# A change to a kernel

A Trainium2 kernel in raw Bass. Each change is traced through the code before it is run; then its result is given, and at the end why.

## The inputs

The reference program's inputs, by name, type and shape:

~~~text
x: float32 [128, 32, 128]
ctx_1024: float32 [128, 257, 128]
mask_BxS2_bk0: bool [128, 257]
mask_Bx1x1xS2_if1: int32 [128, 1, 1, 257]
L0_xattn_g1: float32 [128]
L0_xattn_b1: float32 [128]
L0_xattn_g2: float32 [128]
L0_xattn_b2: float32 [128]
L0_xattn_Wq: float32 [128, 1024]
L0_xattn_Wkv: float32 [128, 2048]
L0_xattn_Wout: float32 [1024, 128]
L0_attn_W_in: float32 [128, 128]
L0_attn_b_in: float32 [128]
L0_attn_W_gate: float32 [128, 128]
L0_attn_b_gate: float32 [128]
L0_attn_forget_lambda: float32 [128]
L0_ffn_w_gate: float32 [384, 128]
L0_ffn_w_up: float32 [384, 128]
L0_ffn_w_down: float32 [128, 384]
L1_xattn_W_q: float32 [128, 128]
L1_xattn_b_q: float32 [128]
L1_xattn_W_k: float32 [128, 128]
L1_xattn_b_k: float32 [128]
L1_xattn_W_v: float32 [128, 128]
L1_xattn_b_v: float32 [128]
L1_xattn_W_o: float32 [128, 128]
L1_xattn_b_o: float32 [128]
L1_attn_W_qkv: float32 [128, 384]
L1_attn_b_qkv: float32 [384]
L1_attn_W_proj: float32 [128, 128]
L1_attn_b_proj: float32 [128]
L1_ffn_gate_w: float32 [16, 128]
L1_ffn_w_gate_up: float32 [16, 128, 128]
L1_ffn_w_down: float32 [16, 64, 128]
L1_ffn_shared_w_gate: float32 [352, 128]
L1_ffn_shared_w_up: float32 [352, 128]
L1_ffn_shared_w_down: float32 [128, 352]
L1_ffn_shared_gate_w: float32 [1, 128]
~~~

## The kernel

This version passes the check below. Parts that the changes do not touch are left out, as marked.

~~~python
from contextlib import ExitStack
import numpy as np
import concourse.bass as bass
from concourse import mybir
F32 = mybir.dt.float32
BF16 = mybir.dt.bfloat16
F32R = mybir.dt.float32r
U8 = mybir.dt.uint8
I32 = mybir.dt.int32
I16 = mybir.dt.int16
ALU = mybir.AluOpType
ACT = mybir.ActivationFunctionType
AX = mybir.AxisListType
ds = bass.ds
P = 128
B, L, D = 128, 32, 128
N_CTX = 257
TOK = B * L
TILES = TOK // P
BPT = P // L
CH = 512
CHUNKS = TOK // CH
H = 16
# ... lines 24 to 26 left out
HG = H // GROUPS
# ... lines 28 to 39 left out
E_N, E_FF = 16, 64
PAIRS = E_N // 2
SH_FF = 352
SH_BLOCKS = [(0, 128), (128, 128), (256, 96)]
# ... lines 44 to 48 left out
def tile_stats(k, t):
    return k.nc.vector.bn_stats(k.stats[:, ds(t, 1), :], k.x[:, ds(t * D, D)])
def ln_stats(k, stack, name, extra=None, sync=None, gpsimd=None):
# ... lines 52 to 59 left out
    with nc.Block() as block:
        @block.vector
        def _(dve):
            if extra is not None:
                nc.vector.bn_stats(stats[:, TILES, :], extra).then_inc(chain, 1)
                dve.wait_ge(chain, 1)
            first = int(extra is not None)
# ... lines 67 to 69 left out
            dve.wait_ge(chain, first + 3)
            nc.vector.tensor_scalar(mean[:], mean_sum[:], 0.5, None, ALU.mult).then_inc(chain, 1)
            nc.vector.scalar_tensor_tensor(mean_diff[:], mean_diff[:], 0.25, mean_diff[:], ALU.mult, ALU.mult).then_inc(chain, 1)
            dve.wait_ge(chain, first + 5)
            nc.vector.scalar_tensor_tensor(var[:], var[:], 1.0 / D, mean_diff[:], ALU.mult, ALU.add).then_inc(chain, 1)
            dve.wait_ge(chain, first + 6)
# ... lines 76 to 87 left out
            if extra is not None:
                nc.vector.tensor_tensor(inner[:], rstd[:], rstd[:], ALU.mult).then_inc(chain, 1)
                dve.wait_ge(chain, first + 11)
                nc.vector.tensor_tensor(var[:], var[:], inner[:], ALU.mult).then_inc(chain, 1)
                dve.wait_ge(chain, first + 12)
                rsqrt(twice, 2, first + 12)
                nc.vector.tensor_tensor(twice[:], twice[:], rstd[:], ALU.mult).then_inc(chain, 1)
                dve.wait_ge(chain, first + 17)
        @block.scalar
        def _(act):
            for n, root in enumerate((rstd,) if extra is None else (rstd, twice)):
# ... lines 99 to 105 left out
def layer_norm_T(k, name, yT):
    nc = k.nc
    with ExitStack() as stack:
# ... lines 109 to 111 left out
        z_ready, turned, copied = k.sem(f"{name}_z_ready"), k.sem(f"{name}_turned"), k.sem(f"{name}_copied")
        with nc.Block() as block:
            @block.vector
            def _(dve):
                with dve.Fori(0, CHUNKS // 4) as g:
# ... lines 117 to 125 left out
            def _(pe):
                pe.sem_inc(turned, 2)
                with pe.Fori(0, CHUNKS // 4) as g:
                    for i in range(4):
                        c, u = g * 4 + i, i % 2
                        pe.wait_ge(z_ready, c + 1)
                        pe.wait_ge(copied, c + 1)
# ... lines 133 to 136 left out
            def _(act):
                act.sem_inc(copied, 2)
                with act.Fori(0, CHUNKS // 4) as g:
                    for i in range(4):
                        c, u = g * 4 + i, i % 2
                        act.wait_ge(turned, c + 3)
                        nc.scalar.activation(yT[:, ds(c * CH, CH)], bank[u][:], ACT.Copy).then_inc(copied, 1)
                act.wait_ge(copied, CHUNKS + 2)
def ln_parts(k, stack, name):
    nc = k.nc
    tile = lambda part: stack.enter_context(nc.sbuf_tensor(f"{name}_{part}", [P, TILES], F32))
    mean, rstd, mean_sum, mean_diff, var, var_eps, inv, error = (tile(part) for part in (
        "mean", "rstd", "mean_sum", "mean_diff", "var", "var_eps", "inv", "error"))
    chain, inv_ready, root_ready = k.sem(f"{name}_chain"), k.sem(f"{name}_inv_ready"), k.sem(f"{name}_root_ready")
    def norm_chain(dve, meanwhile=None):
        stats = k.stats[:, 0:TILES]
# ... lines 153 to 177 left out
def key_order(cols, kt):
    return cols.rearrange("p (j t c) -> p t c j", j=KEY_STEP, t=2)[:, kt]
def setup(k, io):
# ... lines 181 to 183 left out
    k.x = sb("x", [P, TILES * D])
    k.stats = sb("stats", [P, TILES + 1, 6])
# ... lines 186 to 190 left out
    k.head_of_feature = sb("head_of_feature", [P, H])
    k.head_in_group4 = sb("head_in_group4", [P, BPT * HG])
    k.group_of_feature = sb("group_of_feature", [GROUPS, P])
    k.batch_in_tile = sb("batch_in_tile", [P, BPT])
    k.fenwick = sb("fenwick", [P, L])
    k.rank = sb("rank", [P, E_N])
    k.own_value = sb("own_value", [P, D])
    k.ctx_tail = sb("ctx_tail", [B, D])
    k.g1, k.b1, k.g2, k.b2 = (sb(n, [P, D]) for n in ("g1", "b1", "g2", "b2"))
    k.bo, k.bproj = sb("bo", [P, D]), sb("bproj", [P, D])
    k.w_in, k.w_gate = sb("w_inT", [P, P]), sb("w_gateT", [P, P])
    k.wq1, k.wk1, k.wv1, k.wo1 = (sb(n, [P, P]) for n in ("wq1T", "wk1T", "wv1T", "wo1T"))
    k.wqkv, k.wproj = sb("wqkv", [P, 3 * D]), sb("wproj", [P, D])
    k.f_gate, k.f_up, k.f_down = sb("f_gateT", [P, FF0]), sb("f_upT", [P, FF0]), sb("f_downT", [P, FB0, P])
    k.router = sb("router", [P, E_N + 1])
    k.sh_gate, k.sh_up, k.sh_down = sb("sh_gateT", [P, SH_FF]), sb("sh_upT", [P, SH_FF]), sb("sh_downT", [P, 3, D])
    ROWS = 12
    k.cols = sb("cols", [P, ROWS])
    (k.b_in, k.b_gate, k.lam, k.bq1, k.bk1, k.bv1, k.bq2, k.bk2, k.bv2, k.g2c, k.b2c, k.shg) = (
        k.cols[:, j:j + 1] for j in range(ROWS))
    k.xattn0_weights = ExitStack()
    k.A, k.U = (k.xattn0_weights.enter_context(nc.sbuf_tensor(n, [P, H, P], F32)) for n in ("A", "U"))
    with ExitStack() as stack:
        tb = lambda name, shape, dt=F32: stack.enter_context(nc.sbuf_tensor(name, shape, dt))
        rows = tb("rows", [ROWS, D])
        wq0, wkv0, wout0 = tb("wq0", [P, H * DH0]), tb("wkv0", [P, 2 * H * DH0]), tb("wout0", [P, H // 2, D])
        wqT, wkT, wvT = (tb(n, [P, H // 2, P]) for n in ("wq0T", "wk0T", "wv0T"))
        sq = tb("square_weights", [P, 6, P])
        fg, fu, fd = tb("fg", [P, FB0, D]), tb("fu", [P, FB0, D]), tb("fd", [P, FB0, P])
        shg, shu, shd = tb("shg", [P, 3, D]), tb("shu", [P, 3, D]), tb("shd", [P, SH_FF])
        rt = tb("rt", [E_N, D])
        shrow = tb("shrow", [P, P])
        m0, m1 = tb("m0", [B, N_CTX], U8), tb("m1", [B, N_CTX], I32)
        m0b, m1b = tb("m0b", [B, N_CTX], BF16), tb("m1b", [B, N_CTX], BF16)
# ... lines 225 to 269 stand in the diff
        half = lambda t, h: t[DH0 * (h % 2):DH0 * (h % 2 + 1), h // 2, :]
        products = []
        for h in (0, 1, 8, 9):
# ... lines 273 to 279 stand in the diff
        for a, t in ((shg, k.sh_gate), (shu, k.sh_up)):
            for j, (r, m) in enumerate(SH_BLOCKS):
                later_turns.append((t[:, r:r + m].unsqueeze(1), [a[0:m, j, :]]))
        for j, (r, m) in enumerate(SH_BLOCKS):
            later_turns.append((k.sh_down[0:m, j:j + 1, :], [shd[:, r:r + m]]))
        first_product, first_later = len(turns), len(turns) + len(products)
        quant_from = first_later + len(later_turns)
        later_turns.append((k.f_gate[:].rearrange("p (j o) -> p j o", j=FB0), [fg[:, j, :] for j in range(FB0)]))
        later_turns.append((k.f_up[:].rearrange("p (j o) -> p j o", j=FB0), [fu[:, j, :] for j in range(FB0)]))
        later_turns.append((k.f_down[:], [fd[:, j, :] for j in range(FB0)]))
        groups = turns + products + later_turns
        def filled(n):
            dst, srcs = groups[n]
            m = r = P
            if not first_product <= n < first_later:
                m, r = srcs[0].shape[1], srcs[0].shape[0]
            return dst, ps[n % 4][0:m, 0:len(srcs) * r].rearrange("p (n r) -> p n r", r=r)
# ... lines 297 to 316 stand in the diff
                nc.gpsimd.memset(k.minus_rne[:], -RNE)
                nc.gpsimd.memset(k.zero[:], 0.0)
                nc.gpsimd.memset(k.tiny[:], 1e-6).then_inc(consts_ready, 1)
# ... lines 320 to 342 stand in the diff
                    nc.vector.tensor_reduce(qs[:, j, 0, :], blocks(w[:]), AX.X, ALU.max, apply_absolute_value=True)\
                        .then_inc(quant, 1)
                dve.wait_ge(quant, 3)
                nc.vector.tensor_scalar(qs[:, :, 0, :], qs[:, :, 0, :], 1.0 / 7.0, 1e-12, ALU.mult, ALU.max).then_inc(quant, 1)
                dve.wait_ge(quant, 4)
                nc.vector.reciprocal(qs[:, :, 1, :], qs[:, :, 0, :]).then_inc(quant, 1)
                dve.wait_ge(quant, 5)
                flat = lambda a, j: a[:, j, :].rearrange("p (n e) -> p n e", e=WBLK)
                for j, w in enumerate((fg, fu, fd)):
                    nc.vector.tensor_tensor(flat(qt, j), blocks(w[:]), spread(qs[:, j, 1, :]), ALU.mult).then_inc(quant, 1)
                dve.wait_ge(quant, 8)
                nc.vector.tensor_scalar(qt[:], qt[:], RNE, -RNE, ALU.add, ALU.add).then_inc(quant, 1)
# ... lines 355 to 381 stand in the diff
                        pe.wait_ge(copied, n - 3)
                    if first_product <= n < first_later:
                        for j, (lhsT, rhs) in enumerate(srcs):
                            last = nc.tensor.matmul(ps[n % 4][:, j * P:(j + 1) * P], lhsT, rhs, start=True, stop=True)
                    else:
                        m, r = srcs[0].shape[1], srcs[0].shape[0]
                        for j, src in enumerate(srcs):
                            last = nc.tensor.transpose(ps[n % 4][0:m, j * r:(j + 1) * r], src, k.ident[0:r, 0:r])
                    last.then_inc(turned, 1)
def wait(eng, sem, count):
    if not isinstance(count, int) or count > 0:
        eng.wait_ge(sem, count)
def wait_apart(k, eng, sem, count):
    eng.wait_ge(sem, count)
    eng.sem_inc(k.passed, 1)
def run_steps(eng, step, lead, lag=0, rest=8, **place):
    for s in range(-lead, 8):
        step(s // 8, s % 8)
    with eng.bass.Fori(1, (B - rest) // 8, engines=[eng.engine], **place) as g:
        for j in range(8):
            step(g, j)
    for s in range(B - rest, B + lag):
        step(s // 8, s % 8)
def live(g, j, ahead, n=B):
    return not isinstance(g, int) or 0 <= 8 * g + j + ahead < n
def xattn0(k, io):
    nc = k.nc
    with ExitStack() as stack:
        k.latT = stack.enter_context(nc.sbuf_tensor("latT", [P, TOK], F32))
        k.tailT = stack.enter_context(nc.sbuf_tensor("tailT", [P, B], F32))
        sb = lambda name, shape, dt=F32: stack.enter_context(nc.sbuf_tensor(name, shape, dt))
        psum = lambda name: stack.enter_context(nc.psum_tensor(name, [P, CH], F32))
        sem = k.sem
# ... lines 415 to 421 left out
        kept = sb("a_kept", [P, 2, BPT, N_CTX], BF16)
        bias = sb("a_bias", [P, 8, KEYS0])
        qT = sb("a_qT", [P, 2, 2, BPT, H, L], F32R)
# ... lines 425 to 430 left out
        oT = sb("a_oT", [P, H, P])
# ... lines 432 to 438 left out
        stats_ready, mv_ready, var_ready, rstd_ready = sem("a_stats_ready"), sem("a_mv_ready"), sem("a_var_ready"), sem("a_rstd_ready")
# ... lines 440 to 452 left out
        offset = sb("lat_offset", [P, TILES])
        bank, tail_ps = [out_ps[:, u] for u in range(2)], score_ps[0][:, 0:P]
        z2_ready, z2_act, lat_turned, lat_copied, offset_ready = (
            sem(f"lat_{n}") for n in ("z2_ready", "z2_act", "turned", "copied", "offset_ready"))
        lat_scaled, affine_ready, stored = sem("lat_scaled"), sem("lat_affine_ready"), [sem(f"lat_stored{u}") for u in range(2)]
        tail_z, tail_scaled, tail_turned, tail_copied, tail_stored = (
            sem(f"ctx_tail_{n}") for n in ("z", "scaled", "turned", "copied", "stored"))
        wide4 = lambda a: a[:].unsqueeze(1).broadcast_to([P, 4, D])
# ... lines 461 to 469 left out
        def load_raw(sp, g, j):
            sp.dma_start(raw[:, j % 4], io["ctx_1024"][ds(g * 8 + j, 1), 0:2 * P, :].rearrange(
                "b (p t) d -> p (b t) d", t=2)).then_inc(raw_loaded[j % 4], 16)
        def load_kept(sp, t, u):
            sp.dma_start(kept[:, u], k.keep0[ds(t * BPT, BPT), :].unsqueeze(0).broadcast_to([P, BPT, N_CTX])).then_inc(kept_loaded[u], 16)
# ... lines 475 to 478 left out
        def clear(pool):
# ... lines 480 to 482 left out
            for half in (HI, LO):
                nc.gpsimd.tensor_copy(xnT[:, half, :, KEYS0:], k.zero[:].unsqueeze(1).broadcast_to([P, 8, even(KEYS0) - KEYS0]))
            nc.gpsimd.memset(bias[:, :, 2 * P:2 * P + L], 0.0).then_inc(zeroed, 1)
        mean, root, twice = ln_stats(k, stack, "lat_ln", k.ctx_tail[:], first_loads, clear)
        with nc.Block() as block:
            @block.sync
            def _(sp):
                def spread_prob(g, j):
# ... lines 491 to 493 left out
                    for i in range(4):
                        heads = slice(i * L, (i + 1) * L)
                        sp.dma_start(probT[:, n, i].rearrange("p t q -> p (t q)"),
                                     blocks[heads, n].rearrange("c r t g l -> c r (t g l)")).then_inc(probT_loaded[n], 16)
                def step(g, j):
# ... lines 499 to 507 left out
                    if b == 3 and live(g, j, 8):
                        rows = slice(4 * u, 4 * u + 4)
                        batches = ds((t + 2) * BPT, BPT)
                        latents = k.lat_dram[ds((t + 2) * P, P), :].rearrange("(b l) d -> l b d", l=L)
                        for first in (0, P // 2):
                            for r in range(2):
                                sp.dma_start(tail[first + r:first + P // 2:KEY_STEP, rows, :], latents[r * (L // 2):(r + 1) * (L // 2)])\
# ... lines 515 to 530 left out
            def _(pool):
                spread = lambda a: a[:].unsqueeze(1).broadcast_to([P, 2, D])
                def step(g, j):
                    s, t, u, b = g * 8 + j, tile_of(g, j), j // 4, j % 4
                    if live(g, j, 6):
                        n, par = (j + 6) % 8, j % 2
                        pool.wait_ge(z_ready, s + 7)
                        nc.gpsimd.tensor_tensor(xn[:, n], z[:, par], spread(k.g1), ALU.mult).then_inc(scaled, 1)
                        pool.wait_ge(scaled, s + 7)
                        nc.gpsimd.tensor_tensor(xn[:, n], xn[:, n], spread(k.b1), ALU.add).then_inc(xn_ready, 1)
# ... lines 541 to 565 left out
                nc.gpsimd.tensor_tensor(last_row[:, 0, :], last_row[:, 0, :], k.g1[:], ALU.mult).then_inc(tail_scaled, 1)
                pool.wait_ge(tail_scaled, 1)
                nc.gpsimd.tensor_tensor(last_row[:, 1, :], last_row[:, 0, :], k.b1[:], ALU.add).then_inc(tail_scaled, 1)
                for c in range(CHUNKS):
                    pool.wait_ge(lat_scaled, c + 1)
                    nc.gpsimd.tensor_tensor(lat[:, c % 2], lat[:, c % 2], wide4(k.b2), ALU.add).then_inc(affine_ready, 1)
# ... lines 572 to 576 left out
            def _(dve):
                def mask(g, j, grp):
# ... lines 579 to 599 left out
                def step(g, j):
# ... lines 601 to 606 left out
                    if live(g, j, 7):
# ... lines 608 to 611 left out
                        last.then_inc(stats_ready, 1)
# ... lines 613 to 620 left out
                    if live(g, j, 7):
                        par = (j + 1) % 2
                        wait_apart(k, dve, stats_ready, s + 8)
# ... lines 624 to 643 left out
                    if b == 0 and live(g, j, -1):
                        wait_apart(k, dve, x_added, t)
                        tile_stats(k, t - 1).then_inc(x_stats_ready, 1)
                nc.vector.scalar_tensor_tensor(offset[:], mean[:, 0:TILES], -1.0, twice[:, 0:TILES], ALU.mult, ALU.mult).then_inc(offset_ready, 1)
# ... lines 648 to 650 left out
                for c in range(CHUNKS):
# ... lines 652 to 661 left out
                    nc.vector.tensor_tensor(lat[:, u], z2[:, u], wide4(k.g2), ALU.mult).then_inc(lat_scaled, 1)
# ... lines 663 to 668 left out
                dve.wait_ge(x_stats_ready, TILES)
            @block.scalar
            def _(act):
# ... lines 672 to 676 left out
                def normalise(g, j):
                    act.wait_ge(rinv_ready, g * 8 + j + 3)
                    for grp in range(GROUPS):
                        part = prob[:, j % 2, grp, 0:KEYS0]
# ... lines 681 to 725 left out
            def _(pe):
# ... lines 727 to 746 left out
                def tail_values(g, j):
                    if j % 4 == 0:
                        pe.wait_ge(tail_loaded[j // 4], (g + 1) * 80)
                    for half in range(2):
                        part = slice(half * (P // 2), (half + 1) * (P // 2))
# ... lines 752 to 761 left out
                def step(g, j):
# ... lines 763 to 769 left out
                    if b == 0 and live(g, j, -1):
                        pe.wait_ge(oT_ready, s)
                        wait(pe, xnT_ready, s + 5 if live(g, j, 4) else B)
# ... lines 773 to 806 left out
def rglru0(k, io):
    nc = k.nc
    PAIR = 2 * CH
    with ExitStack() as stack:
        sb = lambda name, shape: stack.enter_context(nc.sbuf_tensor(name, shape, F32))
        psum = lambda name: stack.enter_context(nc.psum_tensor(name, [P, CH], F32))
        sem = k.sem
# ... lines 814 to 826 left out
        z_ready, turned, copied, gates_done, in_read, gates_read = (
            sem(f"r_{n}") for n in ("z_ready", "turned", "copied", "gates_done", "in_read", "gates_read"))
# ... lines 829 to 831 left out
        with nc.Block() as block:
            @block.vector
            def _(dve):
# ... lines 835 to 883 left out
                def copy(c):
                    dve.wait_ge(turned, c + 1)
                    nc.vector.tensor_copy(chunk(yT, c), ln_ps[c % 2][:]).then_inc(copied, 1)
# ... lines 887 to 987 left out
            def _(pool):
                def drive(c):
                    pool.wait_ge(copied, c + 1)
                    pool.wait_ge(rooted, c + 1)
                    nc.gpsimd.tensor_tensor(chunk(beta, c), chunk(beta, c), chunk(yT, c), ALU.mult).then_inc(drive_ready, 1)
                def clear(c):
                    pool.wait_ge(squared, c // 2 + 1)
                    nc.gpsimd.tensor_copy(chunk(alpha, c).rearrange("p (b l) -> p b l", l=L)[:, :, 0:1],
                                          k.zero[:].unsqueeze(1).broadcast_to([P, CH // L, 1])).then_inc(cleared, 1)
# ... lines 997 to 1003 left out
            def _(pe):
                def turn(c):
                    pe.wait_ge(z_ready, c + 1)
                    wait(pe, copied, c - 1)
# ... lines 1008 to 1010 left out
                def gates(c):
                    pe.wait_ge(copied, c + 1)
# ... lines 1013 to 1043 left out
def ffn0(k, io):
    nc = k.nc
    W = 2 * CH
    ITEMS = FB0 * TOK // W
    SLOTS = 3
    SIG = 192.0
    SIG_MAX = SIG + 65535.0 / 65536
    with ExitStack() as stack:
        sb = lambda name, shape, dt=F32: stack.enter_context(nc.sbuf_tensor(f"f_{name}", shape, dt))
        psum = lambda name: stack.enter_context(nc.psum_tensor(f"f_{name}", [P, CH], F32))
        sem = lambda name: k.sem(f"f_{name}")
# ... lines 1055 to 1057 left out
        part = sb("part", [P, SLOTS, W])
        rows = sb("rows", [P, 2, P])
# ... lines 1060 to 1086 left out
        copied = {"up": sem("up_copied"), "gate": sem("gate_copied")}
# ... lines 1088 to 1102 left out
        with nc.Block() as block:
            @block.scalar
            def _(act):
# ... lines 1106 to 1120 left out
                def sigmoid(n):
                    wait(act, gs_ready, n - SLOTS + 1)
                    act.wait_ge(g_scaled, n + 1)
                    nc.scalar.activation(part[:, n % SLOTS, :], low(item(all_gate, n)), ACT.Sigmoid, scale=step_of(UG, 1)).then_inc(sig_ready, 1)
# ... lines 1125 to 1150 left out
                for c in range(CHUNKS):
                    if c + 1 < CHUNKS:
                        upper_half(c + 1)
                    for n, t, ps, w in sides:
                        for j in range(FB0):
                            act.wait_ge(done[n], c * FB0 + j + 1)
                            nc.scalar.activation(chunk(t[:, j], c), ps[j][:], ACT.Copy, scale=step_of(Y)).then_inc(copied[n], 1)
# ... lines 1158 to 1181 left out
            def _(pool):
# ... lines 1183 to 1185 left out
                for c in range(1, CHUNKS):
                    pool.wait_ge(y_hi, c + 1)
                    nc.gpsimd.tensor_tensor(chunk(yT, c), chunk(yT, c), k.minus_rne[:].broadcast_to([P, CH]), ALU.add).then_inc(y_clean, 1)
# ... lines 1189 to 1192 left out
            def _(dve):
# ... lines 1194 to 1224 left out
                def find_scale(i, maxima, factor=None):
# ... lines 1226 to 1228 left out
                    nc.vector.tensor_copy(rows[:, 0:n], q[:, 0].unsqueeze(2).broadcast_to([P, n, P])).then_inc(ready, 1)
# ... lines 1230 to 1247 left out
                def max_side(i, c):
                    n, t, ps, w = sides[i]
                    dve.wait_ge(copied[n], (c + 1) * FB0)
# ... lines 1251 to 1334 left out
            def _(pe):
# ... lines 1336 to 1348 left out
                def products(c):
# ... lines 1350 to 1354 left out
                    for n, t, ps, w in sides:
                        for j in range(FB0):
                            wait(pe, copied[n], (c - 1) * FB0 + j + 1)
# ... lines 1358 to 1381 left out
def xattn1(k, io):
    nc = k.nc
    sem = k.sem
    with ExitStack() as stack:
# ... lines 1386 to 1394 left out
        projected, copied, tail_loaded, tail_turned, tail_ready, v_copied, v_stored, bv_ready, bv_done, bo_ready, k_copied = (
            sem(f"b_pre_{n}") for n in ("projected", "copied", "tail_loaded", "tail_turned", "tail_ready",
# ... lines 1397 to 1422 left out
        kept_loaded, v_rows_loaded = ([sem(f"b_{n}_loaded{u}") for u in range(2)] for n in ("kept", "v_rows"))
# ... lines 1424 to 1438 left out
        with nc.Block() as block:
            @block.sync
            def _(sp):
# ... lines 1442 to 1470 left out
                sp.dma_start(tail[:], io["ctx_1024"][:, N_CTX - 1, :]).then_inc(tail_loaded, 16)
# ... lines 1472 to 1481 left out
            def _(pool):
                def keys(t, u, loads):
                    slots = slice(4 * u, 4 * u + 4)
                    wait_apart(k, pool, kept_loaded[u], loads * 16)
                    nc.gpsimd.tensor_scalar(bias[:, slots, :], kept[:, u], NEG0, -NEG0, ALU.mult, ALU.add)
                    pool.wait_ge(k_copied, 1)
                    nc.gpsimd.tensor_copy(kT[:, slots, N_CTX - 1:N_CTX], k_tail[:, ds(t * BPT, BPT)].unsqueeze(2)).then_inc(keys_ready, 1)
                def queries(t, u):
                    pool.wait_ge(copied, t // 4 + 1 if isinstance(t, int) else CHUNKS)
# ... lines 1491 to 1494 left out
                def step(g, j):
                    s, t, u, b = g * 8 + j, tile_of(g, j), j // 4, j % 4
                    if live(g, j, 1):
                        pool.wait_ge(rinv_ready, s + 2)
                        wait(pool, out_ready, s)
                        nc.gpsimd.tensor_tensor(weight[:, (j + 1) % 2].rearrange("p (g f) -> p g f", g=GROUPS),
                                                k.own_value[:].rearrange("p (g f) -> p g f", g=GROUPS),
                                                rinv[:, (j + 1) % 8, :].unsqueeze(2).broadcast_to([P, GROUPS, L]), ALU.mult).then_inc(weight_ready, 1)
                    if live(g, j, 4):
                        n, rows = (j + 4) % 4, (j + 4) // 4 % 2
                        if n == 0:
                            pool.wait_ge(v_rows_loaded[rows], (g + (j + 4) // 8 + 1) * 16)
                        pool.wait_ge(exped, (s + 5) * 4)
                        nc.gpsimd.tensor_tensor(last_part[:, (j + 4) % 8].rearrange("p (g f) -> p g f", g=GROUPS),
                                                v_rows[:, rows, n].rearrange("p (g f) -> p g f", g=GROUPS),
                                                prob[:, n, :, N_CTX - 1:N_CTX].broadcast_to([P, GROUPS, L]), ALU.mult).then_inc(last_ready, 1)
# ... lines 1511 to 1516 left out
                    if b == 2 and live(g, j, 0):
# ... lines 1518 to 1520 left out
                        nc.gpsimd.tensor_tensor(xt, xt, k.bo[:], ALU.add).then_inc(biased, 1)
# ... lines 1522 to 1525 left out
            def _(dve):
                def mask(g, j, grp):
# ... lines 1528 to 1544 left out
                def step(g, j):
# ... lines 1546 to 1557 left out
                    if b == 0 and live(g, j, -1):
# ... lines 1559 to 1563 left out
                        tile_stats(k, t - 1).then_inc(x_stats_ready, 1)
# ... lines 1565 to 1570 left out
                nc.vector.tensor_copy(bv[:], k.bv1.broadcast_to([P, P])).then_inc(bv_ready, 1)
                for c in range(CHUNKS):
# ... lines 1573 to 1581 left out
                    if c == 6:
# ... lines 1583 to 1585 left out
                        nc.vector.tensor_tensor(k.bo[:], bv_ps, k.bo[:], ALU.add).then_inc(bo_ready, 1)
                run_steps(dve, step, LEAD, LAG, REST)
                dve.wait_ge(x_stats_ready, TILES)
            @block.scalar
            def _(act):
# ... lines 1591 to 1612 left out
                def step(g, j):
# ... lines 1614 to 1616 left out
                    if live(g, j, 7) or live(g, j, 0):
                        first = W0 if live(g, j, 0) else C0
                        end = C0 + 2 * P if live(g, j, 7) else C0
                        act.wait_ge(in_turned, s + 8)
                        nc.scalar.activation(turned_in[:, (j + 7) % 8, first:end], in_ps[:, first:end], ACT.Copy).then_inc(in_copied, 1)
# ... lines 1622 to 1624 left out
                def queries(c):
                    act.wait_ge(projected, c + 1)
                    nc.scalar.activation(q_all[:, c * CH:(c + 1) * CH], q_ps[c % 2][:], ACT.Identity, bias=k.bq1).then_inc(copied, 1)
# ... lines 1628 to 1639 left out
            def _(pe):
                def score(g, j):
# ... lines 1642 to 1649 left out
                    for grp in range(GROUPS):
                        rows = slice(grp * 32, grp * 32 + 32)
                        last = nc.tensor.matmul(score_ps[grp][:, 0:N_CTX], qbd[rows, tile, n], kT[rows, (j + 5) % 8, :], start=True, stop=True)
                    last.then_inc(scored, 1)
                def values(g, j, kt):
                    if kt == 0:
                        pe.wait_ge(probT_loaded[pair_slot(j)], pair_loads(g, j))
                    for grp in range(GROUPS):
                        rows = slice(grp * 32, grp * 32 + 32)
# ... lines 1659 to 1704 left out
                def queries(c):
                    pe.wait_ge(ln_copied, c + 1)
                    wait(pe, copied, c - 1)
# ... lines 1708 to 1728 left out
                pe.wait_ge(copied, CHUNKS)
# ... lines 1730 to 1740 left out
def attn1(k, io):
    nc = k.nc
    sem = k.sem
    POOL_HEADS = 12
    split, loads = moe_weights(k, io)
    with ExitStack() as stack:
# ... lines 1747 to 1771 left out
        with nc.Block() as block:
            @block.sync
            def _(sp):
                for target, source in loads:
                    sp.dma_start(target(w_raw), source).then_inc(w_loaded, 16)
                sp.wait_ge(w_loaded, 16 * len(loads))
            @block.gpsimd
            def _(pool):
                def step(g, u):
# ... lines 1781 to 1790 left out
                    if live_tile(g, u, 4):
                        xt = k.x[:, ds((t + 4) * D, D)]
                        wait(pool, z_ready, t + 5)
                        nc.gpsimd.tensor_tensor(xt, xt, k.bproj[:], ALU.add).then_inc(biased, 1)
# ... lines 1795 to 1800 left out
            def _(dve):
                def step(g, u):
# ... lines 1803 to 1820 left out
                    if live_tile(g, u, 3):
                        dve.wait_ge(v_done, t + 4)
                        nc.vector.tensor_tensor(v[:, (u + 3) % 4], v_ps[:].rearrange("p (b d) -> p b d", d=D),
                                                k.own_value[:].unsqueeze(1).broadcast_to([P, BPT, D]), ALU.mult).then_inc(v_ready, 1)
                    if live_tile(g, u, -2):
                        wait_apart(k, dve, x_added, t - 1)
                        tile_stats(k, t - 2).then_inc(x_stats_ready, 1)
# ... lines 1828 to 1840 left out
                def mask_rows():
                    nc.vector.tensor_copy(query_row[:].rearrange("p (b l) -> p b l", l=L),
                                          k.ident[0:L, 0:L].unsqueeze(1).broadcast_to([L, BPT, L])).then_inc(rows_ready, 1)
                    nc.vector.tensor_copy(mask_row[:], k.fenwick[0:L, :].unsqueeze(1).broadcast_to([L, H, L])).then_inc(rows_ready, 1)
                norm_chain(dve, mask_rows)
                run_tiles(dve, step, LEAD, LAG)
                dve.wait_ge(x_stats_ready, TILES)
            @block.scalar
            def _(act):
                def step(g, u):
# ... lines 1851 to 1881 left out
                    if isinstance(g, int) and (-1 <= t < 4 or TILES - 8 <= t < TILES - 3):
                        n = t + 1 if t < 4 else t - (TILES - 8) + 5
                        act.wait_ge(w_loaded, 16 * len(loads))
# ... lines 1885 to 1888 left out
            def _(pe):
                def step(g, u):
# ... lines 1891 to 1895 left out
                    if live_tile(g, u, 1):
# ... lines 1897 to 1903 left out
                        for b in range(BPT):
                            rows = slice(b * L, (b + 1) * L)
# ... lines 1906 to 1908 left out
                    if live_tile(g, u, -2):
                        pe.wait_ge(oT_ready, t - 1)
                        nc.tensor.matmul(proj_ps[:, D:2 * D], oT[:], k.wproj[:], start=True, stop=True).then_inc(proj_done, 1)
# ... lines 1912 to 1917 left out
                    if live_tile(g, u, 3):
# ... lines 1919 to 1922 left out
                        nc.tensor.matmul(qk_ps[:, P:2 * P], k.wqkv[:, D:2 * D], y[:, n, :, 0, :], start=True, stop=True).then_inc(qk_done, 1)
# ... lines 1924 to 1932 left out
                    if live_tile(g, u, 0):
# ... lines 1934 to 1936 left out
                        for grp in range(GROUPS):
                            for b in range(BPT):
                                rows = slice(b * L, (b + 1) * L)
                                cols = slice(grp * HG * DH1, (grp + 1) * HG * DH1)
# ... lines 1941 to 1947 left out
        last = nc.tensor.matmul(out, w(a), x(b), start=(start and n == 0), stop=(stop and n == len(PASSES) - 1))
    return last
def moe_weights(k, io):
# ... lines 1951 to 1954 left out
    last = SH_BLOCKS[2][1]
# ... lines 1956 to 1965 left out
    loads = [(lambda raw: per_expert(raw, 0), gate_up[:, :, 0:E_FF]), (lambda raw: per_expert(raw, 1), gate_up[:, :, E_FF:2 * E_FF]),
             (lambda raw: raw[:, 2, :].rearrange("p (n d) -> p n d", d=D), io["L1_ffn_w_down"].rearrange("(p e) f d -> (e f) p d", e=2))]
    return split, loads
def moe1(k, io):
    nc = k.nc
    sem = k.sem
    SHARED = len(SH_BLOCKS)
# ... lines 1973 to 1978 left out
    with ExitStack() as stack:
# ... lines 1980 to 1985 left out
        rest, marked, first, second = (sb(f"m_{n}", [P, TILES, E_N]) for n in ("rest", "marked", "first", "second"))
# ... lines 1987 to 1999 left out
        z_act, z_dve, z_turned, copied, y_hi, y_lo, routed, gathered, offset_ready, comb_zeroed = (
            sem(f"m_{n}") for n in ("z_act", "z_dve", "z_turned", "copied", "y_hi", "y_lo", "routed", "gathered", "offset_ready", "comb_zeroed"))
        chain, exped, comb_turned = ([sem(f"m_{n}{part}") for part in range(2)] for n in ("chain", "exped", "comb_turned"))
# ... lines 2003 to 2010 left out
        rows = lambda j: SH_BLOCKS[j][1] if j < SHARED else P
# ... lines 2012 to 2038 left out
        with nc.Block() as block:
            @block.sync
            def _(sp):
                def store_weights(part):
                    tiles = tiles_of(part)
                    sp.wait_ge(comb_turned[part], 1)
                    for i in range(BPT):
                        sp.dma_start(k.comb_dram[i, :, tiles.start * L:tiles.stop * L],
                                     combT[i * L:i * L + COLS, tiles, :].rearrange("e t l -> e (t l)")).then_inc(comb_stored, 16)
# ... lines 2048 to 2079 left out
            def _(pe):
# ... lines 2081 to 2087 left out
                def route(c):
                    pe.wait_ge(copied, c + 1)
# ... lines 2090 to 2142 left out
            def _(act):
# ... lines 2144 to 2158 left out
                def exps(part):
                    tiles = tiles_of(part)
                    act.wait_ge(chain[part], 12)
                    nc.scalar.activation(powers[:, 0, tiles], gap[:, tiles], ACT.Exp)
                    nc.scalar.activation(powers[:, 1, tiles], logits[:, tiles, E_N], ACT.Exp, scale=-1.0).then_inc(exped[part], 1)
# ... lines 2164 to 2174 left out
                for c in range(CHUNKS):
                    act.wait_ge(z_turned, c + 1)
                    wait(act, routed, c - 1)
                    nc.scalar.activation(yT[:, c % 2, :], ln_ps[c % 2][:], ACT.Copy).then_inc(copied, 1)
# ... lines 2179 to 2197 left out
            def _(dve):
# ... lines 2199 to 2205 left out
                def low_half(c):
                    dve.wait_ge(y_hi, c + 1)
                    cols = slice(c * CH, (c + 1) * CH)
# ... lines 2209 to 2214 left out
                def route(part, op):
                    tiles = tiles_of(part)
# ... lines 2217 to 2221 left out
                    if op == 0:
                        dve.wait_ge(gathered, AHEAD if part == 0 else CHUNKS)
                    else:
                        dve.wait_ge(chain[part], op)
# ... lines 2226 to 2239 left out
                    if op == 12:
                        dve.wait_ge(exped[part], 1)
# ... lines 2242 to 2258 left out
                def turn_weights(part):
                    tiles = tiles_of(part)
# ... lines 2261 to 2319 left out
def build(nc, io, out):
# ... lines 2321 to 2325 left out
    def sem(name):
        k.in_use.append(nc.alloc_semaphore(name=name))
        return k.in_use[-1]
    k.sem = sem
# ... lines 2330 to 2345 left out
def constants():
# ... lines 2347 to 2352 left out
    c["c_batch_in_tile"] = (p[:, None] // L == np.arange(BPT)).astype(np.float32)
    fenwick = np.zeros((L, L), bool)
# ... lines 2355 to 2364 left out
    c["c_fenwick"] = np.tile(np.where(fenwick, 0.0, -NEG0), (HG, 1)).astype(np.float32)
    c["c_rank"] = np.tile(E_N - np.arange(E_N), (P, 1)).astype(np.float32)
    return c
def kernel(**inputs):
# ... lines 2369 to 2373 left out
    arrays, io = {}, {}
    for name, a in {**inputs, **constants()}.items():
# ... lines 2376 to 2379 left out
        io[name] = nc.dram_tensor(f"in_{name}", a.shape, _mybir.dt.from_np(a.dtype), kind="ExternalInput").ap()
# ... lines 2381 to 2384 left out
~~~

## The check

Each version is built for the chip and then run in the instruction-level simulator with its race detector on. The run must end, and the outputs must be finite and agree with the reference within bounds. A version can fail by a data race, a semaphore race, a deadlock, NaN or inf, wrong values, a read of memory that it has not written, or a refusal by the build. The simulator fills memory that was never written with NaN and refuses most reads of bytes that still belong to an earlier tile.

## Change 1, to the kernel above

~~~diff
--- before.py
+++ after.py
@@ -225,45 +225,42 @@
         qs = tb("qs", [P, 3, 2, FB0 * D // WBLK])
         qt = tb("qt", [P, 3, FB0 * D])
         ps = [stack.enter_context(nc.psum_tensor(f"setup_ps{j}", [P, CH], F32)) for j in range(4)]
-        first_loaded, loaded, pool_loaded, x_loaded = k.sem("first_weights_loaded"), k.sem("weights_loaded"), k.sem("weights_loaded_pool"), k.sem("x_loaded")
+        wq_loaded, wkv_loaded, wout_loaded, ffn_loaded, mask_loaded, turned_loaded, loaded, pool_loaded = (
+            k.sem(f"{n}_loaded") for n in ("wq", "wkv", "wout", "ffn_weights", "mask", "turned_weights", "constants", "constants_pool"))
+        XPART = TILES // 4
+        x_loaded = [k.sem(f"x_loaded{part}") for part in range(4)]
         ident_ready, consts_ready = k.sem("ident_ready"), k.sem("consts_ready")
         quant, quant_ready = k.sem("quant_chain"), k.sem("weights_quantised")
         turned, copied = k.sem("weights_turned"), k.sem("weights_copied")
         stats_ready = k.sem("x_stats_ready")
         rows_ready, mask_ready, mask_stored = k.sem("shared_gate_column"), k.sem("mask_ready"), k.sem("mask_stored")
-        first = [(wkv0[:], io["L0_xattn_Wkv"]), (wq0[:], io["L0_xattn_Wq"]),
-                 (wout0[:], io["L0_xattn_Wout"].rearrange("(p r) d -> r p d", r=P))]
-        loads = [
+        row = lambda ap: ap.rearrange("(a d) -> a d", a=1)
+        from_dram = lambda n: row(io[n]).broadcast_to([P, D])
+        act_turned = [(sq[:, j, :], io[n]) for j, n in enumerate(
+            ("L0_attn_W_in", "L0_attn_W_gate", "L1_xattn_W_q", "L1_xattn_W_k", "L1_xattn_W_v", "L1_xattn_W_o"))]
+        act_turned.append((rt[:], io["L1_ffn_gate_w"]))
+        sync_turned = [(shd[:], io["L1_ffn_shared_w_down"])]
+        for a, n in ((shg, "L1_ffn_shared_w_gate"), (shu, "L1_ffn_shared_w_up")):
+            sync_turned.append((a[:, 0:2, :], io[n][0:2 * P, :].rearrange("(j p) d -> p j d", p=P)))
+            sync_turned.append((a[0:SH_BLOCKS[2][1], 2, :], io[n][2 * P:2 * P + SH_BLOCKS[2][1], :]))
+        for j, n in enumerate(("L0_attn_b_in", "L0_attn_b_gate", "L0_attn_forget_lambda", "L1_xattn_b_q", "L1_xattn_b_k", "L1_xattn_b_v")):
+            sync_turned.append((rows[j:j + 1, :], row(io[n])))
+        sync_turned.append((rows[6:9, :], io["L1_attn_b_qkv"].rearrange("(a d) -> a d", a=3)))
+        sync_turned.append((rows[9:10, :], row(io["L0_xattn_g2"])))
+        sync_turned.append((rows[10:11, :], row(io["L0_xattn_b2"])))
+        sync_turned.append((rows[11:12, :], io["L1_ffn_shared_gate_w"]))
+        masks = [(m0[:], io["mask_BxS2_bk0"].bitcast(U8).rearrange("(b s) -> b s", b=B)), (m1[:], io["mask_Bx1x1xS2_if1"].rearrange("b o u s -> b (o u s)"))]
+        by_pool = [(k.ctx_tail[:], io["ctx_1024"][:, N_CTX - 1, :]), (k.g1[:], from_dram("L0_xattn_g1")), (k.b1[:], from_dram("L0_xattn_b1")),
+                   (k.batch_in_tile[:], io["c_batch_in_tile"]), (k.rank[:], io["c_rank"])]
+        by_sync = [
+            (k.g2[:], from_dram("L0_xattn_g2")), (k.b2[:], from_dram("L0_xattn_b2")),
+            (k.wqkv[:], io["L1_attn_W_qkv"]), (k.wproj[:], io["L1_attn_W_proj"]),
             (k.head_of_feature[:], io["c_head_of_feature"]), (k.head_in_group4[:], io["c_head_in_group4"]),
-            (k.group_of_feature[:], io["c_group_of_feature"]),
-            (k.batch_in_tile[:], io["c_batch_in_tile"]), (k.fenwick[:], io["c_fenwick"]),
-            (k.rank[:], io["c_rank"]),
+            (k.group_of_feature[:], io["c_group_of_feature"]), (k.fenwick[:], io["c_fenwick"]),
             (k.own_value[:], io["c_own_value"]),
-            (k.ctx_tail[:], io["ctx_1024"][:, N_CTX - 1, :]),
-            (k.wqkv[:], io["L1_attn_W_qkv"]), (k.wproj[:], io["L1_attn_W_proj"]),
-            (fg[:], io["L0_ffn_w_gate"].rearrange("(j p) d -> p j d", p=P)),
-            (fu[:], io["L0_ffn_w_up"].rearrange("(j p) d -> p j d", p=P)),
-            (fd[:].rearrange("p j d -> p (j d)"), io["L0_ffn_w_down"]),
-            (shd[:], io["L1_ffn_shared_w_down"]), (rt[:], io["L1_ffn_gate_w"]),
-            (m0[:], io["mask_BxS2_bk0"].bitcast(U8).rearrange("(b s) -> b s", b=B)), (m1[:], io["mask_Bx1x1xS2_if1"].rearrange("b o u s -> b (o u s)")),
+            (k.bo[:], from_dram("L1_xattn_b_o")), (k.bproj[:], from_dram("L1_attn_b_proj")),
         ]
-        for j, n in enumerate(("L0_attn_W_in", "L0_attn_W_gate", "L1_xattn_W_q", "L1_xattn_W_k", "L1_xattn_W_v", "L1_xattn_W_o")):
-            loads.append((sq[:, j, :], io[n]))
-        for a, n in ((shg, "L1_ffn_shared_w_gate"), (shu, "L1_ffn_shared_w_up")):
-            for j, (r, m) in enumerate(SH_BLOCKS):
-                loads.append((a[0:m, j, :], io[n][r:r + m, :]))
-        row = lambda ap: ap.rearrange("(a d) -> a d", a=1)
-        for n, a in (("L0_xattn_g1", k.g1), ("L0_xattn_b1", k.b1), ("L0_xattn_g2", k.g2), ("L0_xattn_b2", k.b2),
-                     ("L1_xattn_b_o", k.bo), ("L1_attn_b_proj", k.bproj)):
-            loads.append((a[:], row(io[n]).broadcast_to([P, D])))
-        for j, n in enumerate(("L0_attn_b_in", "L0_attn_b_gate", "L0_attn_forget_lambda", "L1_xattn_b_q", "L1_xattn_b_k", "L1_xattn_b_v")):
-            first.append((rows[j:j + 1, :], row(io[n])))
-        first.append((rows[6:9, :], io["L1_attn_b_qkv"].rearrange("(a d) -> a d", a=3)))
-        first.append((rows[9:10, :], row(io["L0_xattn_g2"])))
-        first.append((rows[10:11, :], row(io["L0_xattn_b2"])))
-        first.append((rows[11:12, :], io["L1_ffn_shared_gate_w"]))
-        by_sync, by_pool = loads[0::4] + loads[1::4] + loads[2::4], loads[3::4]
-        turns = [(k.cols[:].unsqueeze(1), [rows[:]])]
+        turns = []
         for w, base, t in ((wq0, 0, wqT), (wkv0, 0, wkT), (wkv0, H * DH0, wvT)):
             for h in range(0, H // 2, 4):
                 turns.append((t[:, h:h + 4, :], [w[:, base + (h + j) * P:base + (h + j + 1) * P] for j in range(4)]))
@@ -273,7 +270,7 @@
             heads = range(h, h + 8, 2)
             products.append((k.A[:, h:h + 7:2, :], [(half(wqT, i), half(wkT, i)) for i in heads]))
             products.append((k.U[:, h:h + 7:2, :], [(half(wvT, i), half(wout0, i)) for i in heads]))
-        later_turns = []
+        later_turns = [(k.cols[:].unsqueeze(1), [rows[:]])]
         for j, a in enumerate((k.w_in, k.w_gate, k.wq1, k.wk1, k.wv1, k.wo1)):
             later_turns.append((a[:].unsqueeze(1), [sq[:, j, :]]))
         later_turns.append((k.router[:, 0:E_N].unsqueeze(1), [rt[:]]))
@@ -297,20 +294,30 @@
         with nc.Block() as block:
             @block.sync
             def _(sp):
-                sp.dma_start(k.x[:].rearrange("p (t d) -> p t d", d=D),
-                             io["x"].rearrange("(t b) l d -> (b l) t d", b=BPT)).then_inc(x_loaded, 16)
-                for dst, src in first[1::2]:
-                    sp.dma_start(dst, src).then_inc(first_loaded, 16)
+                def load_x(part):
+                    tiles = slice(part * XPART, (part + 1) * XPART)
+                    sp.dma_start(k.x[:].rearrange("p (t d) -> p t d", d=D)[:, tiles, :],
+                                 io["x"].rearrange("(t b) l d -> (b l) t d", b=BPT)[:, tiles, :]).then_inc(x_loaded[part], 16)
+                sp.dma_start(wq0[:], io["L0_xattn_Wq"]).then_inc(wq_loaded, 16)
+                load_x(0)
+                load_x(1)
+                for w, n in ((fg, "L0_ffn_w_gate"), (fu, "L0_ffn_w_up")):
+                    sp.dma_start(w[:], io[n].rearrange("(j p) d -> p j d", p=P)).then_inc(ffn_loaded, 16)
+                sp.dma_start(fd[:].rearrange("p j d -> p (j d)"), io["L0_ffn_w_down"]).then_inc(ffn_loaded, 16)
+                for dst, src in sync_turned:
+                    sp.dma_start(dst, src).then_inc(turned_loaded, 16)
+                load_x(2)
+                load_x(3)
                 for dst, src in by_sync:
                     sp.dma_start(dst, src).then_inc(loaded, 16)
                 sp.wait_ge(mask_ready, 2)
                 sp.dma_start(k.keep0, m0b[:]).then_inc(mask_stored, 16)
                 sp.dma_start(k.keep1, m1b[:]).then_inc(mask_stored, 16)
+                sp.wait_ge(loaded, 16 * len(by_sync))
+                sp.wait_ge(pool_loaded, 16 * len(by_pool))
                 sp.wait_ge(mask_stored, 32)
             @block.gpsimd
             def _(pool):
-                for dst, src in by_pool:
-                    pool.dma_start(dst, src).then_inc(pool_loaded, 16)
                 nc.gpsimd.memset(k.ident[:], 0.0).then_inc(ident_ready, 1)
                 nc.gpsimd.memset(k.minus_half[:], -0.5)
                 nc.gpsimd.memset(k.rne[:], RNE)
@@ -320,23 +327,28 @@
                 pool.wait_ge(ident_ready, 1)
                 nc.gpsimd.affine_select(out=k.ident[:], in_=k.ident[:], compare_op=ALU.not_equal, fill=1.0, base=0,
                                         pattern=[[-1, P]], channel_multiplier=1).then_inc(ident_ready, 1)
+                for dst, src in masks:
+                    pool.dma_start(dst, src).then_inc(mask_loaded, 16)
+                for dst, src in by_pool:
+                    pool.dma_start(dst, src).then_inc(pool_loaded, 16)
                 pool.wait_ge(ident_ready, 2)
                 pool.wait_ge(consts_ready, 1)
             @block.vector
             def _(dve):
-                dve.wait_ge(x_loaded, 16)
-                with dve.Fori(0, TILES // 4) as g:
-                    for j in range(4):
-                        last = tile_stats(k, g * 4 + j)
+                def stats_of(part):
+                    dve.wait_ge(x_loaded[part], 16)
+                    for t in range(part * XPART, (part + 1) * XPART):
+                        last = tile_stats(k, t)
                     last.then_inc(stats_ready, 1)
-                dve.wait_ge(stats_ready, TILES // 4)
-                dve.wait_ge(loaded, 16 * len(by_sync))
-                dve.wait_ge(pool_loaded, 16 * len(by_pool))
+                stats_of(0)
+                stats_of(1)
+                dve.wait_ge(mask_loaded, 16 * len(masks))
                 nc.vector.tensor_copy(m0b[:, 0:2 * P].rearrange("b (r c) -> b c r", c=L), m0[:, 0:2 * P].rearrange("b (c r) -> b c r", c=L))
                 nc.vector.tensor_copy(m0b[:, 2 * P:N_CTX], m0[:, 2 * P:N_CTX]).then_inc(mask_ready, 1)
                 nc.vector.tensor_scalar(m1b[:, 0:2 * P].rearrange("b (r c) -> b c r", c=L), m1[:, 0:2 * P].rearrange("b (c r) -> b c r", c=L),
                                         0.0, None, ALU.not_equal)
                 nc.vector.tensor_scalar(m1b[:, 2 * P:N_CTX], m1[:, 2 * P:N_CTX], 0.0, None, ALU.not_equal).then_inc(mask_ready, 1)
+                dve.wait_ge(ffn_loaded, 48)
                 blocks = lambda a: a.rearrange("p j (n e) -> p (j n) e", e=WBLK)
                 spread = lambda a: a.unsqueeze(2).broadcast_to([P, FB0 * D // WBLK, WBLK])
                 for j, w in enumerate((fg, fu, fd)):
@@ -355,27 +367,34 @@
                 dve.wait_ge(quant, 9)
                 for j, w in enumerate((fg, fu, fd)):
                     nc.vector.tensor_tensor(blocks(w[:]), flat(qt, j), spread(qs[:, j, 0, :]), ALU.mult).then_inc(quant_ready, 1)
-                dve.wait_ge(copied, 1)
+                stats_of(2)
+                stats_of(3)
+                dve.wait_ge(copied, first_later + 1)
                 nc.vector.tensor_copy(k.router[:, E_N:E_N + 1], k.shg).then_inc(rows_ready, 1)
                 dve.wait_ge(rows_ready, 1)
+                dve.wait_ge(stats_ready, 4)
             @block.scalar
             def _(act):
-                for dst, src in first[0::2]:
-                    act.dma_start(dst, src).then_inc(first_loaded, 16)
+                act.dma_start(wkv0[:], io["L0_xattn_Wkv"]).then_inc(wkv_loaded, 16)
+                act.dma_start(wout0[:], io["L0_xattn_Wout"].rearrange("(p r) d -> r p d", r=P)).then_inc(wout_loaded, 16)
+                for dst, src in act_turned:
+                    act.dma_start(dst, src).then_inc(turned_loaded, 16)
                 for n in range(len(groups)):
                     act.wait_ge(turned, n + 1)
                     nc.scalar.activation(*filled(n), ACT.Copy).then_inc(copied, 1)
                 act.wait_ge(copied, len(groups))
             @block.tensor
             def _(pe):
-                pe.wait_ge(first_loaded, 16 * len(first))
                 pe.wait_ge(ident_ready, 2)
+                pe.wait_ge(wq_loaded, 16)
                 for n, (dst, srcs) in enumerate(groups):
+                    if n == H // 8:
+                        pe.wait_ge(wkv_loaded, 16)
                     if n == first_product:
+                        pe.wait_ge(wout_loaded, 16)
                         pe.wait_ge(copied, first_product)
                     if n == first_later:
-                        pe.wait_ge(loaded, 16 * len(by_sync))
-                        pe.wait_ge(pool_loaded, 16 * len(by_pool))
+                        pe.wait_ge(turned_loaded, 16 * (len(act_turned) + len(sync_turned)))
                     if n == quant_from:
                         pe.wait_ge(quant_ready, 3)
                     if n >= 4:
~~~

### Trace

1. The diff, hunk by hunk.
   - Semaphores: `first_loaded` and `weights_loaded` go. Eight `_loaded` semaphores come, plus a list `x_loaded` of four, and `XPART = TILES // 4`.
   - Load lists: `first` and `loads` become `act_turned`, `sync_turned`, `masks`, `by_pool`, `by_sync`. `shg` and `shu` load their first two blocks in one DMA.
   - Turns: `k.cols` moves from the head of `turns` to the head of `later_turns`.
   - sync: `wq0`, four parts of x, FFN weights, `sync_turned`, `by_sync`, mask stores, two new waits.
   - gpsimd: DMAs move behind the constants.
   - vector: `stats_of(part)` replaces the `Fori`, and the waits change.
   - scalar and tensor: `wkv0`, `wout0` and `act_turned` issued from ACT; PE waits are split.

2. Names and counts. Eight names unpack from eight strings. TILES = 4096/128 = 32, so XPART = 8. The printed uses of `first` and `first_loaded` as load names are all replaced, and every use of `x_loaded` is indexed. Semaphores rise by eight here (4 load semaphores become 12) against the 256 on the core, of which some are reserved. The total in use cannot be formed from the printed lines; the phase prints only about two dozen.

3. Is any old load lost? Old `first`: `wkv0` and `wout0` go to ACT, `wq0` to sync, rows 0 to 5, 6:9, 9, 10 and 11 to `sync_turned`. Old `loads`: the two head tables, `group_of_feature`, `fenwick`, `own_value`, `wqkv`, `wproj`, g2, b2, bo and bproj are in `by_sync`. `batch_in_tile`, `rank`, `ctx_tail`, g1 and b1 are in `by_pool`. `fg`, `fu`, `fd` have direct loads; `shd`, `shg`, `shu` are in `sync_turned`; six `sq` and `rt` are in `act_turned`; m0 and m1 are in `masks`. Nothing is missing, and all 12 rows of `rows` get written.

4. Shapes of the merged loads. `a[:, 0:2, :]` takes source rows 0 to 255 as `(j p) d -> p j d`, so block j, partition p is row 128j+p, equal to the old `io[n][r:r + m, :]` for r = 0 and 128. The third takes rows 256 to 351 into `a[0:96, 2, :]`, matching `SH_BLOCKS`. The x parts take tiles 0:8, 8:16, 16:24, 24:32 on both sides of the same rearrangement. All have a contiguous last dim and no cast or transpose, so they are legal on the HWDGE queues.

5. Group numbering. `turns` now holds 3 × 2 = 6 groups, so `first_product` = 6. Products: four h values, two each, 8, so `first_later` = 14. `later_turns` before the FFN: cols 1, squares 6, router 1, gate/up 6, down 3 = 17, so `quant_from` = 31 and 34 groups in all. Groups 0 and 1 read `wq0`, 2 to 5 read `wkv0`; `H // 8` = 2 puts the `wkv_loaded` wait exactly at group 2. At group 6 PE waits `wout_loaded` and `copied` 6, so all of `wqT`, `wkT`, `wvT` are written before a product reads them.

6. cols as group 14. `rows` is [12, 128], so m = 128 and r = 12; `filled(14)` gives `ps[2][0:128, 0:12]` viewed [128, 1, 12], matching `k.cols[:].unsqueeze(1)`. Before writing bank 2 PE waits `copied` 14 − 3 = 11, the copy of group 10, the last user of that bank. The middle trip n = 20 waits 17, the copy of 16; the last, n = 33, waits 30, the copy of 29. No bank is overwritten early.

7. Can a partial count satisfy a DMA wait? The Trainium skill's DMA page warns that two DMAs in flight on one semaphore can fill each other's count. `turned_loaded`: 7 on ACT and 15 on sync (1 + 4 + 6 + 4), and the sole wait is 16 × 22 = 352, the whole total. `ffn_loaded` waits 48 for three DMAs, `mask_loaded` 32 for two, `loaded` and `pool_loaded` their whole totals. Each x part and each of wq, wkv, wout has its own semaphore with 16. No intermediate value is ever relied on, even with two queues finishing in any order.

8. Removed PE waits on `loaded` and `pool_loaded`. What does PE read from group 14? `rows`, `sq`, `rt`, `shg`, `shu`, `shd`: every one under 352. From group 31 it reads `fg`, `fu`, `fd`, guarded by `quant_ready` 3. Those increments come from DVE instructions writing the dequantised weights after `dve.wait_ge(ffn_loaded, 48)`, so the loads are ordered transitively. `k.ident` is held by `ident_ready` 2.

9. Removed DVE waits. The mask ops read m0 and m1 after `mask_loaded` 32. The first `tensor_reduce` reads `fg` after 48. `tile_stats(k, t)` reads x columns of its own part after `x_loaded[part]` 16: t = 0 to 7 on part 0, 24 to 31 on part 3. With a Python int, `ds(t, 1)` writes `stats[:, t]`; tile 32, the extra row, is untouched. `stats_ready` climbs once per part to 4, and DVE waits 4 at the end.

10. Router column. `k.shg` is column 11 of `k.cols`, written by ACT for group 14. DVE waits `first_later + 1` = 15, reached only when group 14's copy completes, since ACT alone increments `copied` in order. The old constant 1 would have matched group 0; the new one follows the move. DVE writes router column 16 while ACT's group 21 writes columns 0 to 15: disjoint bytes.

11. Is there a wait cycle? DVE needs x parts and masks, all issued without waits on DVE: sync issues every load before `mask_ready`, and Pool waits only on its own constants before its DMAs. PE at 31 needs `quant_ready`, which DVE gives before waiting `copied` 15. PE reaches 14 on DMAs and ACT copies alone. ACT issues its DMAs before its first `turned` wait. The graph has no loop.

12. Block end. Which transfers could outlive the block and tear `rows` or the scratch? Sync waits `loaded`, `pool_loaded` and `mask_stored` 32; DVE waits the four x parts, masks and FFN; PE waits wq, wkv, wout and 352. Every DMA has a waiter, and the two waits that left DVE and PE reappear on sync, so `k.g1`, `k.ctx_tail` and the rest are landed before a later phase. `mask_ready` 2 orders m0b and m1b before their stores.

13. Weighing. No step leaves a fault. The riskiest new access is the DVE read of `k.shg` after the cols group moved behind the products, closed by `dve.wait_ge(copied, first_later + 1)`. Next are the PE reads fed by two queues, closed by the full 352 count. The remaining doubt lies in unprinted lines and the semaphore total. The forecast is that the version passes.

Verdict before the run: it passes the check (chance of passing: 91 in 100).

### Result

The version passed the check. It also gave the right result on a Trainium2 chip.

## Why change 1 passed

A near version failed with a semaphore race:

~~~text
SemaphoreRace: SP (I-75) increments semaphore 106:constants_loaded from 80 to 96 and is not ordered after Pool (I-391)'s wait for it >= 80, which can be met by Pool (I-105) (incremented it to 16), Pool (I-106) (incremented it to 32), Pool (I-107) (incremented it to 48), Pool (I-108) (incremented it to 64), Pool (I-109) (incremented it to 80) and also by Pool (I-106) (incremented it to 32), Pool (I-107) (incremented it to 48), Pool (I-108) (incremented it to 64), Pool (I-109) (incremented it to 80) and this update: on hardware the wait may pass after either.
~~~

From that version to this one:

~~~diff
--- before.py
+++ after.py
@@ -226,6 +226,6 @@
         qt = tb("qt", [P, 3, FB0 * D])
         ps = [stack.enter_context(nc.psum_tensor(f"setup_ps{j}", [P, CH], F32)) for j in range(4)]
-        wq_loaded, wkv_loaded, wout_loaded, ffn_loaded, mask_loaded, turned_loaded, loaded = (
-            k.sem(f"{n}_loaded") for n in ("wq", "wkv", "wout", "ffn_weights", "mask", "turned_weights", "constants"))
+        wq_loaded, wkv_loaded, wout_loaded, ffn_loaded, mask_loaded, turned_loaded, loaded, pool_loaded = (
+            k.sem(f"{n}_loaded") for n in ("wq", "wkv", "wout", "ffn_weights", "mask", "turned_weights", "constants", "constants_pool"))
         XPART = TILES // 4
         x_loaded = [k.sem(f"x_loaded{part}") for part in range(4)]
@@ -314,5 +314,6 @@
                 sp.dma_start(k.keep0, m0b[:]).then_inc(mask_stored, 16)
                 sp.dma_start(k.keep1, m1b[:]).then_inc(mask_stored, 16)
-                sp.wait_ge(loaded, 16 * (len(by_sync) + len(by_pool)))
+                sp.wait_ge(loaded, 16 * len(by_sync))
+                sp.wait_ge(pool_loaded, 16 * len(by_pool))
                 sp.wait_ge(mask_stored, 32)
             @block.gpsimd
@@ -330,5 +331,5 @@
                     pool.dma_start(dst, src).then_inc(mask_loaded, 16)
                 for dst, src in by_pool:
-                    pool.dma_start(dst, src).then_inc(loaded, 16)
+                    pool.dma_start(dst, src).then_inc(pool_loaded, 16)
                 pool.wait_ge(ident_ready, 2)
                 pool.wait_ge(consts_ready, 1)
~~~

The change could most easily have broken where constants arrive from two queues. `by_pool` holds 5 loads, so its total is 16 × 5 = 80; `by_sync` holds 11, total 176.

In the near version both lists ran `.then_inc(loaded, 16)`. The message names a Pool wait (I-391) for `constants_loaded` >= 80. Four Pool loads plus the SP increment (I-75) could meet it as well as all five Pool loads, and nothing orders I-75 after the wait or after those five loads. No printed line holds a Pool wait for 80. It is likely a wait for Pool's own loads, since 80 is exactly their sum; its origin is not shown. The printed SP wait for the sum of both lists was not the wait named.

Here `pool.dma_start(dst, src).then_inc(pool_loaded, 16)` puts Pool's five loads on their own semaphore, so only those five can meet 80, and SP waits each total separately. The rule is the message's: a wait that different increments can meet is a race when an increment it did not count is ordered neither after the wait nor after the increments it counted. The Trainium skill's DMA page warns of the same hazard when DMAs in flight share one semaphore.

`turned_loaded` is still shared by ACT and SP, but its only printed wait is for the whole 16 × 22 = 352. The moved column is kept right by `dve.wait_ge(copied, first_later + 1)`, which is 15, after group 14. The version also passed on a chip.

The trace in hindsight. The forecast was right. Step 7 decided it: it recounted each load semaphore and found every printed wait at a whole total. One detail of step 11 is loose: PE does not reach group 14 on "DMAs and ACT copies alone", since it first waits `ident_ready` 2 from Pool. Pool gives that without waiting on another engine, so the finding of no loop stands.

Its test, applied to printed waits only, would not have exposed the near version, whose SP wait was also a whole total. The Pool wait for 80 appears only in the message, and step 13 put the risk at the `k.shg` read instead. The semaphore total left open in step 2 is settled, since the build went through, and so is the doubt about unprinted lines for the inputs run.

To carry over. When loads issued by several queues are regrouped onto semaphores, check each wait against every queue that increments its semaphore. A count equal to one queue's share is unsafe if another queue also increments it and that increment is ordered neither after the wait nor after the increments the wait counted.
